# A change to a kernel

A Trainium2 kernel in raw Bass. Each change is traced through the code before it is run; then its result is given, and at the end why.

## The inputs

From the reference program:

~~~python
kernel_name = 'mk_gnn_ffn_d4_gnn_r16_c24d12'
~~~

The reference program's inputs, by name, type and shape:

~~~text
x: float32 [3125, 256]
src: int32 [53125]
dst: int32 [53125]
edge_attr_64: float32 [53125, 64]
edge_weight: float32 [53125]
L0_gnn_W: float32 [256, 256]
L0_gnn_b: float32 [256]
L0_gnn_a_src: float32 [1, 8, 32]
L0_gnn_a_trg: float32 [1, 8, 32]
L0_ffn_Wr: float32 [256, 8]
L0_ffn_br: float32 [8]
L0_ffn_W1: float32 [8, 256, 512]
L0_ffn_b1: float32 [8, 512]
L0_ffn_W2: float32 [8, 512, 256]
L0_ffn_b2: float32 [8, 256]
L0_ffn_gamma: float32 [256]
L0_ffn_beta: float32 [256]
L1_gnn_weight: float32 [256, 256]
L1_ffn_router_w1: float32 [256, 128]
L1_ffn_router_b1: float32 [128]
L1_ffn_router_w2: float32 [128, 6]
L1_ffn_router_b2: float32 [6]
L1_ffn_expert_w1: float32 [6, 256, 256]
L1_ffn_expert_b1: float32 [6, 256]
L1_ffn_expert_w2: float32 [6, 256, 256]
L1_ffn_expert_b2: float32 [6, 256]
L1_ffn_expert_w3: float32 [6, 256, 256]
L1_ffn_expert_b3: float32 [6, 256]
L2_gnn_W1: float32 [256, 256]
L2_gnn_b1: float32 [256]
L2_gnn_W2: float32 [256, 256]
L2_gnn_b2: float32 [256]
L2_gnn_W3: float32 [256, 256]
L2_gnn_b3: float32 [256]
L2_ffn_router_w: float32 [32, 256]
L2_ffn_router_b: float32 [32]
L2_ffn_W1: float32 [32, 256, 64]
L2_ffn_b1: float32 [32, 64]
L2_ffn_W2: float32 [32, 64, 256]
L2_ffn_b2: float32 [32, 256]
L3_gnn_W1: float32 [320, 256]
L3_gnn_b1: float32 [256]
L3_gnn_W2: float32 [256, 256]
L3_gnn_b2: float32 [256]
L3_gnn_Wg: float32 [320, 256]
L3_gnn_bg: float32 [256]
L3_gnn_gamma: float32 [256]
L3_gnn_beta: float32 [256]
L3_ffn_gamma: float32 [256]
L3_ffn_beta: float32 [256]
L3_ffn_Wr: float32 [256, 8]
L3_ffn_br: float32 [8]
L3_ffn_W1: float32 [8, 256, 512]
L3_ffn_b1: float32 [8, 512]
L3_ffn_W2: float32 [8, 512, 256]
L3_ffn_b2: float32 [8, 256]
~~~

## The kernel

This version passes the check below. Parts that the changes do not touch are left out, as marked.

~~~python
from contextlib import ExitStack
import concourse.bass as bass
from concourse import mybir
F32 = mybir.dt.float32
I32 = mybir.dt.int32
ALU = mybir.AluOpType
ACT = mybir.ActivationFunctionType
X = mybir.AxisListType.X
RMAX = bass.bass_isa.ReduceOp.max
P = 128
NT = 25
N = P * NT
REAL = 3125
LASTP = REAL - P * (NT - 1)
EC = 128
NCH = 416
ER = 4
D = 256
KD = D // 128
RING = 5
LOT = 8
GR = 16
AL = 6
HEADS, HF = 8, 32
# ... lines 25 to 29 left out
RUN = NCH
# ... lines 31 to 33 left out
CWID = 7 * P
# ... lines 35 to 41 stand in the diff
        self.base = 0
    def at(self, n):
        return n + self.base
    def passed(self, n):
        self.base += n
class Signals:
    def __init__(self, sig):
        self.loaded = sig("loaded")
        self.chain = sig("chain")
        self.act_step = sig("act_step")
        self.pe_step = sig("pe_step")
        self.pool_step = sig("pool_step")
# ... lines 54 to 57 left out
        self.turned = sig("turned")
        self.evicted = sig("evicted")
        self.xn_copied = sig("xn_copied")
        self.stored = sig("stored")
        self.used = sig("used")
        self.one_hot = sig("one_hot")
        self.agg_ready = sig("agg_ready")
# ... lines 65 to 83 left out
        self.var_ready = sig("var_ready")
        self.sd_ready = sig("sd_ready")
        self.scaled = sig("scaled")
# ... lines 87 to 89 left out
        self.steps = steps
        self.count = 0
# ... lines 92 to 96 left out
class Carver:
    def __init__(self, flat):
        self.flat = flat
        self.used = 0
    def take(self, partitions, columns):
        self.used += columns
        return self.flat[0:partitions, self.used - columns:self.used]
# ... lines 104 to 110 left out
def build_in(nc, io, out, ctx):
    def sb(name, shape, dt=F32, c=ctx):
        return c.enter_context(nc.sbuf_tensor(name, shape, dt))
    def sig(name):
        return Signal(ctx.enter_context(nc.semaphore(name)))
    xres = sb("xres", [P, NT, D])
    xn = sb("xn", [P, NT, D])
    featT = sb("featT", [128, KD, N + EC])
    stage = sb("stage", [128, RING, 512])
    ident = sb("ident", [128, 128])
    iota = sb("iota", [EC, EC])
# ... lines 122 to 124 left out
    ew = sb("ew", [EC, NCH])
# ... lines 126 to 129 left out
    ps = ctx.enter_context(nc.psum_tensor("ps", [128, 8, 512], F32))
# ... lines 131 to 138 left out
    gath = [sig(f"gathered{j}") for j in range(AL * ER)]
    tgt_in = [sig(f"targets{h}") for h in range(AL)]
    row_in = [sig(f"target_rows{h}") for h in range(AL)]
    store = [sig(f"row_store{j}") for j in range(RING)]
    wload = [sig(f"weights{e}") for e in range(8)]
# ... lines 144 to 149 left out
    def hold_pool(s, count):
        hold(nc.gpsimd, nc.gpsimd, g.gate_pool, s, count)
    def hold_pe(s, count):
        hold(nc.tensor, nc.tensor, g.gate_pe, s, count)
# ... lines 154 to 159 left out
    def dram(name, shape):
        return nc.dram_tensor(name, shape, F32).ap()
    t_att = dram("t_att", [N, AROW])
    t_tgt = dram("t_tgt", [N + EC, 2 * HEADS])
    t_row = dram("t_row", [N, D])
    t_dst = dram("t_dst", [128, RUN])
    t_cells = dram("t_cells", [N * CW + 128 * RUN, 1])
    t_count = t_cells[0:N * CW, :].rearrange("(s w) a -> s (w a)", w=CW)
# ... lines 168 to 175 stand in the diff
        k, j = merges[m]
# ... lines 177 to 189 left out
        found = keys[:, len(merges) % 2, 0:RUN]
# ... lines 191 to 206 left out
    marked = []
# ... lines 208 to 221 left out
        def _(pool):
            count_edges(pool, many)
            if seen[0] == RUN and not looped:
                looped.append(True)
                add_loops(pool)
    def normalize(tag, src, gamma=None, beta=None, to_xn=False, to_featT=False, table=None, scale=None, add_to_x=False, count=0):
# ... lines 228 to 353 left out
    NLOT = NT // RING
    def lot_of(i):
        return range(RING * i, RING * (i + 1))
    def moments(chain, i, src):
        lot = slice(RING * i, RING * (i + 1))
# ... lines 359 to 370 left out
        lot = slice(RING * i, RING * (i + 1))
# ... lines 372 to 374 left out
    def scales(dve, chain, i, done, offset=True, by=None):
        lot = slice(RING * i, RING * (i + 1))
# ... lines 377 to 383 left out
        if offset:
            nc.vector.scalar_tensor_tensor(nb, mean, -1.0, rstd, ALU.mult, ALU.mult).then_inc(g.scaled.sem, 1)
    def row_of(act, t, src, lots_done):
# ... lines 387 to 392 stand in the diff
            pe.wait_ge(g.evicted.sem, g.evicted.at(t - 1))
# ... lines 394 to 399 left out
    def tiles(load, turn_weights, pe_ops, dve_ops, per, sp_rows=None, feat=featT, extra=False, count=0):
        NL = len(load)
# ... lines 402 to 555 left out
                    def link(ins):
                        after(mark(ins))
# ... lines 558 to 743 left out
    def att_pass(own, hst, shift, top, sums, zeros):
        LOTS = AL
# ... lines 746 to 761 left out
                def _(pool):
                    gathers(pool, t_att, rows, R, g.msg_done)
# ... lines 764 to 889 left out
        g.chain.passed(4 * NL + 6), g.added.passed(3 + NCH), g.evicted.passed(NL)
        for s in (g.msg_done, g.agg_ready):
# ... lines 892 to 911 stand in the diff
                        for j in range(ER):
                            nc.vector.tensor_scalar(hot[:, ER * h + j, :], iota[:], dloc[:, bass.ds(ER * m + j, 1)],
                                                    weight[:, bass.ds(ER * m + j, 1)], ALU.is_equal, ALU.mult).then_inc(g.one_hot.sem, 1)
                    def add(m, i, h, first):
                        for j, b in enumerate(starts(dve, nc.vector, m)):
                            n = ER * m + j
                            dve.wait_ge(g.agg_ready.sem, g.agg_ready.at(n + 1))
                            dve.wait_ge(g.added.sem, g.added.at(1 + n))
# ... lines 920 to 933 stand in the diff
                        pe.wait_ge(gath[j].sem, gath[j].at(16 * i + 16))
                        pe.wait_ge(g.one_hot.sem, g.one_hot.at(n + 1))
# ... lines 936 to 943 left out
                    with pe.Fori(1, NCH // GR) as i:
                        for j in range(GR):
                            body(GR * i + j, i, j, False)
                    for j in range(NCH % GR):
# ... lines 948 to 954 stand in the diff
# ... lines 955 to 982 left out
                def _(pool):
                    nc.gpsimd.partition_all_reduce(top[:, 1, 0:1], top[:, 0, 0:1], EC, RMAX).then_inc(g.pool_step.sem, 1)
                @block.vector
                def _(dve):
                    nc.vector.tensor_tensor(flat(own), flat(own), flat(shift), ALU.subtract).then_inc(g.chain.sem, 1)
                @block.scalar
                def _(act):
                    act.wait_ge(g.chain.sem, g.chain.at(1))
                    nc.scalar.activation(flat(own), flat(own), ACT.Exp)
                    act.wait_ge(g.pool_step.sem, g.pool_step.at(1))
                    nc.scalar.activation(flat(shift), flat(shift), ACT.Exp, bias=top[0:P, 1, 0:1], scale=-1.0).then_inc(g.act_step.sem, 1)
                @block.vector
                def _(dve):
                    dve.wait_ge(g.act_step.sem, g.act_step.at(1))
                    nc.vector.scalar_tensor_tensor(flat(shift), flat(shift), 1e-10, flat(own), ALU.mult, ALU.add)
# ... lines 998 to 1001 left out
                def _(dve):
                    nc.vector.tensor_scalar(deg[:, 1, :], deg[:, 0, :], 1.0, None, ALU.add).then_inc(g.chain.sem, 1)
                    dve.wait_ge(g.act_step.sem, g.act_step.at(1))
                    nc.vector.reciprocal(dinv[:], deg[:, 0, :]).then_inc(g.chain.sem, 1)
                @block.scalar
                def _(act):
                    act.wait_ge(g.chain.sem, g.chain.at(1))
                    nc.scalar.activation(deg[:, 0, :], deg[:, 1, :], ACT.Sqrt).then_inc(g.act_step.sem, 1)
            g.chain.passed(2), g.act_step.passed(1)
    def finish_sums(rw1, rb1, rw2, rb2, rh, L, E, iota_e, many):
        RH = 128
        AB, ABANKS, ZB, HB, LB = 0, 3, 3, 5, 7
        NL = 5
        AHEAD = 2 * RING
        with ExitStack() as c:
            w = sb("fs_w", [128, KD, D], F32, c)
            with nc.Block() as block:
                @block.gpsimd
                def _(pool):
                    nc.gpsimd.iota(iota_e[:], [[1, 32]], base=0, channel_multiplier=0, allow_small_or_imprecise_dtypes=True)
                    count_edges(pool, many)
                @block.sync
                def _(sp):
                    sp.dma_start(w[:], halves(io["L1_gnn_weight"])).then_inc(g.loaded.sem, 16)
                    sp.dma_start(rw1[:], halves(io["L1_ffn_router_w1"])).then_inc(g.loaded.sem, 16)
                    sp.dma_start(rw2[:], io["L1_ffn_router_w2"]).then_inc(g.loaded.sem, 16)
# ... lines 1028 to 1033 stand in the diff
                        if t >= ABANKS:
# ... lines 1035 to 1037 left out
                        mm.then_inc(g.agg_ready.sem, 1)
# ... lines 1039 to 1101 left out
    def convolutions():
# ... lines 1103 to 1106 left out
        with ExitStack() as c:
# ... lines 1108 to 1133 left out
            with nc.Block() as block:
                @block.gpsimd
                def _(pool):
                    nc.gpsimd.iota(own_head[:], [[1, N]], base=0, channel_multiplier=0, allow_small_or_imprecise_dtypes=True).then_inc(g.pool_step.sem, 1)
# ... lines 1138 to 1256 left out
                def _(dve):
# ... lines 1258 to 1264 left out
                    for l in range(LAYERS):
                        for q, (t0, nt) in enumerate(QUARTERS):
                            for i in range(nt):
# ... lines 1268 to 1275 left out
                                else:
                                    nc.vector.tensor_tensor(xres[:, t, :], xres[:, t, :], h[:, n % 4, :], ALU.add).then_inc(g.chain.sem, 1)
        for n, sem in enumerate(wload):
            sem.passed(16 * ((LOADS * LAYERS - n + CR - 1) // CR))
        g.used.passed(LOADS * LAYERS), g.loaded.passed(32 * LAYERS), g.turned.passed(4 * LAYERS), g.pe_step.passed(4 * LAYERS)
# ... lines 1281 to 1309 stand in the diff
                    for j in range(RING):
                        sp.wait_ge(store[j].sem, store[j].at(16 * NLOT))
# ... lines 1312 to 1327 left out
                def _(dve):
                    chain = Chain(dve, g.chain)
                    def biased(t):
                        if t >= RING:
# ... lines 1332 to 1344 stand in the diff
                        scales(dve, chain, i, i)
                    for t in range(RING * (NLOT - 2), NT):
# ... lines 1347 to 1357 left out
        g.chain.passed(marked.pop()), g.loaded.passed(16 * NL), g.used.passed(NT), g.hid_done.passed(NT), g.hid_ready.passed(NT)
# ... lines 1359 to 1366 stand in the diff
        with ExitStack() as c:
# ... lines 1368 to 1374 left out
            pre = sb("eg_pre", [EC, GE, 2 * D], F32, c)
# ... lines 1376 to 1380 left out
                def _(pool):
                    gathers(pool, t_edge, rows, GE, g.gpre_done)
# ... lines 1383 to 1488 left out
    def finish_gated(gcol, bcol, wr, br, L, E, iota_e):
        with ExitStack() as c:
# ... lines 1491 to 1494 left out
            with nc.Block() as block:
                @block.sync
                def _(sp):
# ... lines 1498 to 1500 left out
                    sp.dma_start(br, io["L3_ffn_br"].partition_broadcast(P)).then_inc(g.loaded.sem, 16)
# ... lines 1502 to 1507 stand in the diff
                    pool.wait_ge(g.loaded.sem, g.loaded.at(16 * NL))
                    for i in range(NLOT):
                        x = xres[:, RING * i:RING * (i + 1), :]
                        nc.gpsimd.tensor_tensor(x, x, gb[:, 1:2, :].to_broadcast([P, RING, D]), ALU.add).then_inc(g.pool_step.sem, 1)
# ... lines 1512 to 1581 left out
    def choose(L, T, E, softmaxes, picks, iota_e, work, load_scale=None, index_out=None, pw=None, many=0):
# ... lines 1583 to 1594 left out
                def link(ins):
                    count[0] += 1
                    ins.then_inc(ch.sem, 1)
                    dve.wait_ge(ch.sem, ch.at(count[0]))
# ... lines 1599 to 1647 left out
            def _(act):
                for at, ap in marks:
                    act.wait_ge(ch.sem, ch.at(at))
                    nc.scalar.activation(ap, ap, ACT.Exp).then_inc(g.act_step.sem, 1)
# ... lines 1652 to 1655 left out
            def _(pool):
                nc.gpsimd.iota(iota_e[:], [[1, 32]], base=0, channel_multiplier=0, allow_small_or_imprecise_dtypes=True)
    def norm_route(raw, w, bias, L, E, iota_e):
# ... lines 1659 to 1661 left out
        with nc.Block() as block:
            @block.gpsimd
            def _(pool):
                nc.gpsimd.iota(iota_e[:], [[1, 32]], base=0, channel_multiplier=0, allow_small_or_imprecise_dtypes=True)
            @block.sync
# ... lines 1667 to 1672 stand in the diff
# ... lines 1673 to 1707 left out
            def _(act):
                deviation(act, 0, 0)
                for i in range(NLOT):
                    if i + 1 < NLOT:
                        deviation(act, i + 1, i + 1)
                    for t in lot_of(i):
                        turned_row(act, t, ZB)
        g.chain.passed(marked.pop()), g.loaded.passed(32), g.pe_step.passed(1), g.staged.passed(1), g.y_ready.passed(1)
        g.xn_copied.passed(NT), g.turned.passed(NT), g.evicted.passed(NT), g.var_ready.passed(NLOT), g.sd_ready.passed(NLOT)
    def two_experts(w1, b1, w2, bias, acc):
        E, F = 2, 4
# ... lines 1719 to 1778 left out
# ... lines 1779 to 1786 stand in the diff
# ... lines 1787 to 1793 left out
# ... lines 1794 to 1816 stand in the diff
                    pe.wait_ge(g.pool_step.sem, g.pool_step.at(1))
                    for q, (t0, t1) in enumerate(halves_):
# ... lines 1819 to 1824 stand in the diff
                        count[0] += 1
                        ins.then_inc(g.chain.sem, 1)
                        dve.wait_ge(g.chain.sem, g.chain.at(count[0]))
# ... lines 1828 to 1861 left out
                    link(nc.vector.tensor_tensor(run[r], run[r], te[:].unsqueeze(1).to_broadcast([P, NT, E]), ALU.add))
# ... lines 1863 to 1871 stand in the diff
        cut = Carver(featT[:].rearrange("p k n -> p (k n)"))
        xd = stage[0:P].rearrange("p r c -> p (r c)")[:, 0:RI * D].rearrange("p (r d) -> p r d", r=RI)
        inT = [cut.take(128, R * P * ((w[0] + 127) // 128)).rearrange("p (r k t) -> p r k t", r=R, t=P) for w in layers]
        pre = [cut.take(P, R * w[1]).rearrange("p (r d) -> p r d", r=R) for w in layers]
# ... lines 1876 to 1887 left out
        turned = [g.turned, g.pre_ready, g.hid_ready]
        in_ready = [g.evicted, g.relu_done, g.hid_done]
# ... lines 1890 to 1913 stand in the diff
            def _(pe):
                pe.wait_ge(g.loaded.sem, g.loaded.at(16 * LD))
                def turn(l):
# ... lines 1917 to 1923 stand in the diff
                            hold_pe(in_ready[l], n)
# ... lines 1925 to 1983 left out
        for q in (turned, in_ready, product, biased):
            for l in range(NLAY):
                q[l].passed(TS)
# ... lines 1987 to 2055 stand in the diff
                    marked.append(chain.count)
                @block.scalar
                def _(act):
                    for i in range(NLOT):
# ... lines 2060 to 2068 stand in the diff
        with ExitStack() as c:
# ... lines 2070 to 2073 left out
            pw = sb("f0_pw", [P, 2, 1], F32, c)
            iota_e = sb("f0_iota", [P, 32], F32, c)
            work = sb("f0_work", [P, 6 * E + 4], F32, c)
# ... lines 2077 to 2086 left out
                def _(sp):
                    sp.dma_start(wr[:], halves(io["L0_ffn_Wr"])).then_inc(g.loaded.sem, 16)
                    sp.dma_start(br[:], io["L0_ffn_br"].partition_broadcast(P)).then_inc(g.loaded.sem, 16)
# ... lines 2090 to 2099 left out
                def _(pe):
                    pe.wait_ge(g.loaded.sem, g.loaded.at(32))
                    pe.wait_ge(g.chain.sem, g.chain.at(3))
                    for k in range(KD):
                        mm = nc.tensor.matmul(ps[0:P, 0, 0:E], mean[:, k, 0:P], wr[:, k, :], start=(k == 0), stop=(k == KD - 1))
                    mm.then_inc(g.turned.sem, 1)
# ... lines 2106 to 2118 left out
                def _(pe):
                    for j in range(2):
                        pe.wait_ge(wload[j].sem, wload[j].at(64))
                        mm = nc.tensor.transpose(ps[:, 0, 4 * j:4 * j + 4], b1rows[:, j, :], ident[0:4, 0:4])
                    mm.then_inc(g.turned.sem, 1)
# ... lines 2124 to 2138 left out
    def ffn1():
        E, RH = 6, 128
# ... lines 2141 to 2147 stand in the diff
                rw1 = sb("f1_rw1", [128, KD, RH], F32, c2)
# ... lines 2149 to 2153 left out
                work = featT[0:P].rearrange("p k n -> p (k n)")
# ... lines 2155 to 2159 left out
            loads = []
# ... lines 2161 to 2176 stand in the diff
                raw = sb("f2_rw", [E, D], F32, c2)
# ... lines 2178 to 2181 left out
                work = featT[0:P].rearrange("p k n -> p (k n)")
# ... lines 2183 to 2189 left out
            loads = [(w1[:].rearrange("p e k h -> p (e k) h"), io["L2_ffn_W1"].rearrange("e (k p) h -> p (e k) h", p=128)),
# ... lines 2191 to 2202 stand in the diff
        with ExitStack() as c:
# ... lines 2204 to 2210 stand in the diff
                wr = sb("f3_wr", [128, KD, E], F32, c2)
# ... lines 2212 to 2214 left out
                work = featT[0:P].rearrange("p k n -> p (k n)")
# ... lines 2216 to 2221 left out
            loads = [(w1[:].rearrange("p e k f -> p (e k) f"), io["L3_ffn_W1"].rearrange("e (k p) f -> p (e k) f", p=128)),
# ... lines 2223 to 2233 stand in the diff
            own = sb("own", [P, NT, HEADS], F32, c)
# ... lines 2235 to 2241 left out
    stages = [
# ... lines 2243 to 2249 stand in the diff
        edge_gated,
# ... lines 2251 to 2261 left out
def kernel(**inputs):
# ... lines 2263 to 2269 left out
    for name in _INS:
# ... lines 2271 to 2279 left out
        io[name] = nc.dram_tensor("in_" + name, a.shape, _mybir.dt.from_np(a.dtype), kind="ExternalInput").ap()
    for name in ("src", "dst"):
        a = _np.ascontiguousarray(arrays["in_" + name].T.reshape(128, RUN))
        arrays[f"in_{name}_run"] = a
        io[name + "_run"] = nc.dram_tensor(f"in_{name}_run", a.shape, _mybir.dt.from_np(a.dtype), kind="ExternalInput").ap()
# ... lines 2285 to 2288 left out
~~~

## The check

Each version is built for the chip and then run in the instruction-level simulator with its race detector on. The run must end, and the outputs must be finite and agree with the reference within bounds. A version can fail by a data race, a semaphore race, a deadlock, NaN or inf, wrong values, a read of memory that it has not written, or a refusal by the build. The simulator fills memory that was never written with NaN and refuses most reads of bytes that still belong to an earlier tile.

## Change 1, to the kernel above

~~~diff
--- before.py
+++ after.py
@@ -35,7 +35,8 @@
 ZC = CW // 8
 SORT = 512
 EARLY_CLEARS = 8
-SUM_COUNTS = 30
+YR = 5
+SUM_COUNTS = 60
 class Signal:
     def __init__(self, sem):
         self.sem = sem
@@ -168,8 +169,7 @@
     t_diag = t_cells[0:N * (CW + 1), :].rearrange("(i w) a -> i (w a)", w=CW + 1)[:, 0:1]
     t_edge = dram("t_edge", [N, 2 * D])
     TSMAX = max(2 * NT + 8, NT + 32) - 1
-    t_disp = dram("t_disp", [TSMAX * P, D])
-    t_back = dram("t_back", [TSMAX * P, D])
+    t_back = dram("t_back", [2 * N + TSMAX * P, D])
     merges = [(k, k >> i) for k in (2 << e for e in range(SORT.bit_length() - 1)) for i in range(1, k.bit_length())]
     looped = []
     def sort_step(dve, keys, m):
@@ -387,6 +387,10 @@
         if t % RING == 0:
             act.wait_ge(g.scaled.sem, g.scaled.at(lots_done + 1))
         nc.scalar.activation(xn[:, t, :], src(t), ACT.Identity, bias=small[:, 6, t:t + 1], scale=small[:, 5, t:t + 1]).then_inc(g.xn_copied.sem, 1)
+    def store_rows(sp):
+        for t in range(NT):
+            sp.wait_ge(g.xn_copied.sem, g.xn_copied.at(t + 1))
+            sp.dma_start(t_row[P * t:P * (t + 1), :], xn[:, t, :]).then_inc(store[t % RING].sem, 16)
     def turn_row(pe, t, bank):
         pe.wait_ge(g.xn_copied.sem, g.xn_copied.at(t + 1))
         if t >= 2:
@@ -892,20 +896,18 @@
             s.passed(NCH)
         for s in (g.turned, g.tile_ready, g.gate_done, g.act_step, g.one_hot):
             s.passed(NL)
-    def edge_pass(tag, table, weight, clear):
+    def edge_pass(tag, table, weight):
         with ExitStack() as c:
             rows = sb(tag + "_rows", [EC, GR, D], F32, c)
             hot = sb(tag + "_hot", [EC, GR, EC], F32, c)
             NL, LOTS = NCH // ER, GR // ER
             BANKS = 8
-            ZF = -(-TSMAX // (2 * RING))
             with nc.Block() as block:
                 @block.gpsimd
                 def _(pool):
                     gathers(pool, table, rows, GR, g.agg_ready)
                 @block.vector
                 def _(dve):
-                    nc.vector.memset(stage[:], 0.0).then_inc(g.act_step.sem, 1)
                     nc.vector.memset(featT[:], 0.0).then_inc(g.added.sem, 1)
                     dve.wait_ge(g.added.sem, g.added.at(1))
                     def one_hots(m, i, h, first):
@@ -920,14 +922,6 @@
                             f = featT[:, :, bass.ds(b, EC)]
                             nc.vector.tensor_tensor(f, f, ps[:, (ER * h + j) % BANKS, 0:KD * EC].rearrange("p (k t) -> p k t", k=KD), ALU.add).then_inc(g.added.sem, 1)
                     steps(dve, NL, LOTS, [(LOTS - 1, one_hots), (0, add)])
-                @block.sync
-                def _(sp):
-                    sp.wait_ge(g.act_step.sem, g.act_step.at(1))
-                    for t in range(0, TSMAX, 2 * RING):
-                        k = min(2 * RING, TSMAX - t)
-                        sp.dma_start(clear[t * P:(t + k) * P, :].rearrange("(k p) d -> p k d", p=P),
-                                     stage[0:P].rearrange("p r (a d) -> p (r a) d", d=D)[:, 0:k, :]).then_inc(g.loaded.sem, 16)
-                    sp.wait_ge(g.loaded.sem, g.loaded.at(16 * ZF))
                 @block.tensor
                 def _(pe):
                     def body(n, i, j, first):
@@ -948,7 +942,6 @@
                         body(NCH - NCH % GR + j, NCH // GR, j, False)
         gathers_passed(GR)
         g.agg_ready.passed(NCH), g.one_hot.passed(NCH), g.added.passed(1 + NCH)
-        g.act_step.passed(1), g.loaded.passed(16 * ZF)
     def turn_back(extra_rows):
         def pe_ops(j, x):
             for k in range(KD):
@@ -1028,6 +1021,7 @@
                     sp.dma_start(rb2[:], io["L1_ffn_router_b2"].partition_broadcast(P)).then_inc(g.loaded.sem, 16)
                     with nc.allow_non_contiguous_dma(reason="128 numbers"):
                         sp.dma_start(rb1[:], io["L1_ffn_router_b1"].rearrange("(p a) -> p a", a=1)).then_inc(g.loaded.sem, 16)
+                    store_rows(sp)
                 @block.tensor
                 def _(pe):
                     def weigh(t):
@@ -1281,29 +1275,23 @@
         g.pool_step.passed(1), g.gate_done.passed(2), g.core_ready.passed(LAYERS), g.relu_done.passed(2 * LAYERS)
         g.agg_ready.passed(4 * NQ * LAYERS), g.evicted.passed(4 * NQ * LAYERS)
         g.y_ready.passed(NT * LAYERS), g.chain.passed(2 * NT * LAYERS)
-    def collect_and_project(slot, TS):
+    def collect_and_project():
         with ExitStack() as c:
-            y = sb("cp_y", [P, GR, D], F32, c)
+            y = sb("cp_y", [P, YR, RING, D], F32, c)
             w = sb("cp_w", [128, KD, 2 * D], F32, c)
             b = sb("cp_b", [P, 2 * D], F32, c)
             h = sb("cp_h", [P, RING, 2 * D], F32, c)
             ZB, HB, HBANKS = 0, 2, 6
             NL = 4
             with nc.Block() as block:
-                @block.gpsimd
-                def _(pool):
-                    for t in range(NT):
-                        j = t % GR
-                        if t >= GR:
-                            pool.wait_ge(g.used.sem, g.used.at(t - GR + 1))
-                        nc.gpsimd.indirect_dma_start(out=y[:, j, :], out_offset=None, in_=t_back[0:TS * P, :],
-                                                     in_offset=bass.IndirectOffsetOnAxis(ap=slot[:, 0, t:t + 1], axis=0)).then_inc(gath[j].sem, 16)
                 @block.sync
                 def _(sp):
+                    load_back(sp, y, 1, range(0, 1))
                     sp.dma_start(w[:, :, 0:D], halves(io["L3_gnn_W1"][0:D, :])).then_inc(g.loaded.sem, 16)
                     sp.dma_start(w[:, :, D:2 * D], halves(io["L3_gnn_Wg"][0:D, :])).then_inc(g.loaded.sem, 16)
                     sp.dma_start(b[:, 0:D], io["L3_gnn_b1"].partition_broadcast(P)).then_inc(g.loaded.sem, 16)
                     sp.dma_start(b[:, D:2 * D], io["L3_gnn_bg"].partition_broadcast(P)).then_inc(g.loaded.sem, 16)
+                    load_back(sp, y, 1, range(1, NLOT))
                     for t in range(NT):
                         sp.wait_ge(g.hid_done.sem, g.hid_done.at(t + 1))
                         sp.dma_start(t_edge[P * t:P * (t + 1), :], h[:, t % RING, :]).then_inc(store[t % RING].sem, 16)
@@ -1332,13 +1320,14 @@
                             dve.wait_ge(store[t % RING].sem, store[t % RING].at(16 * (t // RING)))
                         dve.wait_ge(g.hid_ready.sem, g.hid_ready.at(t + 1))
                         nc.vector.tensor_tensor(h[:, t % RING, :], ps[:, HB + t % HBANKS, :], b[:], ALU.add).then_inc(g.hid_done.sem, 1)
-                    dve.wait_ge(g.loaded.sem, g.loaded.at(16 * NL))
                     for i in range(NLOT):
-                        for t in lot_of(i):
-                            dve.wait_ge(gath[t % GR].sem, gath[t % GR].at(16 * (t // GR + 1)))
-                            nc.vector.scalar_tensor_tensor(xres[:, t, :], y[:, t % GR, :], 0.0, xres[:, t, :], ALU.max, ALU.add).then_inc(g.used.sem, 1)
+                        dve.wait_ge(wload[i % YR].sem, wload[i % YR].at(16 * (i // YR + 1)))
+                        for j, t in enumerate(lot_of(i)):
+                            nc.vector.scalar_tensor_tensor(xres[:, t, :], y[:, i % YR, j, :], 0.0, xres[:, t, :], ALU.max, ALU.add).then_inc(g.used.sem, 1)
                         dve.wait_ge(g.used.sem, g.used.at(RING * (i + 1)))
                         moments(chain, i, lambda t: xres[:, t, :])
+                        if i == 2:
+                            dve.wait_ge(g.loaded.sem, g.loaded.at(16 * NL))
                         if i >= 2:
                             for t in lot_of(i - 2):
                                 biased(t)
@@ -1359,8 +1348,7 @@
         g.xn_copied.passed(NT), g.turned.passed(NT), g.evicted.passed(NT), g.var_ready.passed(NLOT), g.sd_ready.passed(NLOT), g.scaled.passed(NLOT)
         for s in store:
             s.passed(16 * NLOT)
-        for j in range(GR):
-            gath[j].passed(16 * ((NT - j + GR - 1) // GR))
+        load_back_passed(1)
     def edge_gated():
         DE = 64
         GE = 2 * ER
@@ -1502,6 +1490,7 @@
                     with nc.allow_non_contiguous_dma(reason="512 numbers"):
                         sp.dma_start(gcol[:], io["L3_ffn_gamma"].rearrange("(k p) -> p k", p=128)).then_inc(g.loaded.sem, 16)
                         sp.dma_start(bcol[:], io["L3_ffn_beta"].rearrange("(k p) -> p k", p=128)).then_inc(g.loaded.sem, 16)
+                    store_rows(sp)
                 @block.gpsimd
                 def _(pool):
                     nc.gpsimd.iota(iota_e[:], [[1, 32]], base=0, channel_multiplier=0, allow_small_or_imprecise_dtypes=True)
@@ -1667,6 +1656,7 @@
             def _(sp):
                 sp.dma_start(raw, io["L2_ffn_router_w"]).then_inc(g.loaded.sem, 16)
                 sp.dma_start(bias, io["L2_ffn_router_b"].partition_broadcast(P)).then_inc(g.loaded.sem, 16)
+                store_rows(sp)
             @block.tensor
             def _(pe):
                 pe.wait_ge(g.loaded.sem, g.loaded.at(32))
@@ -1779,8 +1769,9 @@
         for s in (g.hid_ready, g.hid_done):
             s.passed(F * E * (NB + (1 if NT % BT else 0)))
         g.y_ready.passed(NT), g.y_done.passed(NT), g.staged.passed(NT)
-    def dispatch(tag, E, picks, work, slot, expert, leads, TS, loads, many=0):
+    def dispatch(tag, E, picks, work, take_row, put_row, expert, leads, TS, loads, many=0):
         halves_ = ((0, 13), (13, NT))
+        HOT = 10
         with ExitStack() as c:
             upper = sb(tag + "_upper", [P, P], F32, c)
             by_tile = lambda k: work[:, k * NT * E:(k + 1) * NT * E].rearrange("p (t e) -> p t e", e=E)
@@ -1794,23 +1785,33 @@
             pos = sb(tag + "_pos", [P, picks, NT], F32, c)
             ecmp = stage[0:1].rearrange("p r c -> p (r c)")[:, 0:TS * E].rearrange("p (s e) -> p s e", e=E)
             ef = sb(tag + "_ef", [1, TS], F32, c)
+            tile_i = sb(tag + "_tile_i", [P, picks, NT], I32, c)
+            tile_f = sb(tag + "_tile_f", [P, picks, NT], F32, c)
+            ids = sb(tag + "_ids", [P, picks, NT], F32, c)
+            spare = sb(tag + "_spare", [P, TS], F32, c)
+            back = sb(tag + "_back", [P, 3, TS], F32, c)
+            pairs = NT * picks
+            lots = [range(m, min(m + HOT, pairs)) for m in range(0, pairs, HOT)]
+            cut = Carver(featT[:].rearrange("p k n -> p (k n)"))
+            by_slot_hot = cut.take(P, 2 * HOT * P).rearrange("p (q m s) -> p q m s", q=2, s=P)
+            by_tile_hot = cut.take(P, pairs * TS).rearrange("p (m s) -> p m s", s=TS)
+            flat = lambda ap: ap[:].rearrange("p k t -> p (k t)")
+            IB = 4
             count = [0]
             with nc.Block() as block:
                 @block.sync
                 def _(sp):
                     for d, s in loads:
                         sp.dma_start(d, s).then_inc(g.loaded.sem, 16)
+                    for s in store:
+                        sp.wait_ge(s.sem, s.at(16 * NLOT))
                 @block.gpsimd
                 def _(pool):
                     nc.gpsimd.affine_select(out=upper[:], in_=ones[0:P, 0:P], pattern=[[1, P]], compare_op=ALU.is_gt, fill=0.0,
                                             base=0, channel_multiplier=-1).then_inc(g.pool_step.sem, 1)
+                    nc.gpsimd.iota(ids[:], [[N, picks], [P, NT]], base=1, channel_multiplier=1, allow_small_or_imprecise_dtypes=True)
+                    nc.gpsimd.iota(spare[:], [[P, TS]], base=picks * N + 1, channel_multiplier=1, allow_small_or_imprecise_dtypes=True).then_inc(g.pool_step.sem, 1)
                     count_edges(pool, many)
-                    pool.wait_ge(g.turned.sem, g.turned.at(2))
-                    for t in range(NT):
-                        for k in range(picks):
-                            nc.gpsimd.indirect_dma_start(out=t_disp[0:TS * P, :], out_offset=bass.IndirectOffsetOnAxis(ap=slot[:, k, t:t + 1], axis=0),
-                                                         in_=xn[:, t, :], in_offset=None).then_inc(g.stored.sem, 16)
-                    pool.wait_ge(g.stored.sem, g.stored.at(16 * NT * picks))
                 @block.tensor
                 def _(pe):
                     pe.wait_ge(g.chain.sem, g.chain.at(1))
@@ -1819,6 +1820,11 @@
                         nc.tensor.matmul(ps[0:P, q, 0:(t1 - t0) * E], upper[:], a[:, t0:t1, :].rearrange("p t e -> p (t e)"), start=True, stop=True)
                         mm = nc.tensor.matmul(ps[0:P, 2 + q, 0:(t1 - t0) * E], ones[0:P, 0:P], a[:, t0:t1, :].rearrange("p t e -> p (t e)"), start=True, stop=True)
                     mm.then_inc(g.turned.sem, 1)
+                    for q, lot in enumerate(lots):
+                        pe.wait_ge(g.one_hot.sem, g.one_hot.at(lot.stop + q + 1))
+                        for m in lot:
+                            mm = nc.tensor.matmul(ps[:, IB, 0:TS], by_slot_hot[:, q % 2, m % HOT, :], by_tile_hot[:, m, :], start=(m == 0), stop=(m == pairs - 1))
+                        mm.then_inc(g.agg_ready.sem, 1)
                 @block.vector
                 def _(dve):
                     def link(ins):
@@ -1863,9 +1869,33 @@
                     for k in range(picks):
                         link(nc.vector.tensor_tensor(run[1 - r], run[r], hot(k), ALU.mult))
                         link(nc.vector.tensor_reduce(pos[:, k, :], run[1 - r], X, ALU.add))
-                    nc.vector.tensor_copy(slot[:], pos[:]).then_inc(g.turned.sem, 1)
-            g.chain.passed(count[0]), g.turned.passed(2), g.pool_step.passed(1), g.stored.passed(16 * NT * picks)
-    def expert_tiles(E, TS, expert, leads, LD, layers, per_tile=0, affine=None):
+                    link(nc.vector.tensor_copy(tile_i[:], pos[:]))
+                    link(nc.vector.tensor_scalar(tile_i[:], tile_i[:], P.bit_length() - 1, None, ALU.logical_shift_right))
+                    link(nc.vector.tensor_copy(tile_f[:], tile_i[:]))
+                    link(nc.vector.scalar_tensor_tensor(pos[:], tile_f[:], -float(P), pos[:], ALU.mult, ALU.add))
+                    dve.wait_ge(g.pool_step.sem, g.pool_step.at(2))
+                    for q, lot in enumerate(lots):
+                        if q >= 2:
+                            dve.wait_ge(g.agg_ready.sem, g.agg_ready.at(q - 1))
+                        nc.vector.tensor_tensor(by_slot_hot[:, q % 2, 0:len(lot), :], iota[:].unsqueeze(1).to_broadcast([P, len(lot), P]),
+                                                flat(pos)[:, lot.start:lot.stop].unsqueeze(2).to_broadcast([P, len(lot), P]), ALU.is_equal).then_inc(g.one_hot.sem, 1)
+                        for m in lot:
+                            nc.vector.tensor_scalar(by_tile_hot[:, m, :], iota[:, 0:TS], flat(tile_f)[:, m:m + 1], flat(ids)[:, m:m + 1], ALU.is_equal, ALU.mult).then_inc(g.one_hot.sem, 1)
+                    dve.wait_ge(g.agg_ready.sem, g.agg_ready.at(len(lots)))
+                    found, fixed, free = (back[:, q, :] for q in range(3))
+                    link(nc.vector.tensor_copy(found, ps[:, IB, 0:TS]))
+                    link(nc.vector.scalar_tensor_tensor(free, found, 0.0, spare[:], ALU.is_equal, ALU.mult))
+                    link(nc.vector.scalar_tensor_tensor(free, found, -1.0, free, ALU.add, ALU.add))
+                    link(nc.vector.tensor_copy(put_row[:], free))
+                    if picks == 2:
+                        link(nc.vector.tensor_scalar(fixed, found, float(N), -float(N), ALU.is_gt, ALU.mult))
+                        link(nc.vector.tensor_tensor(found, found, fixed, ALU.add))
+                    link(nc.vector.tensor_scalar(found, found, -1.0, 0.0, ALU.add, ALU.max))
+                    nc.vector.tensor_copy(take_row[:], found)
+            g.chain.passed(count[0]), g.turned.passed(1), g.pool_step.passed(2), g.one_hot.passed(pairs + len(lots)), g.agg_ready.passed(len(lots))
+            for s in store:
+                s.passed(16 * NLOT)
+    def expert_tiles(E, TS, take_row, put_row, expert, leads, LD, layers, per_tile=0, affine=None):
         NLAY = len(layers)
         R = 4
         RI = LOT
@@ -1890,24 +1920,26 @@
         product = [g.tile_ready, g.core_ready, g.y_ready]
         biased = [g.staged, g.msg_done, g.y_done]
         with nc.Block() as block:
-            @block.sync
-            def _(sp):
-                def rows_in(n, i, j, first):
-                    if not first:
-                        sp.wait_ge(turned[0].sem, turned[0].at(n - RI + 1))
-                    sp.dma_start(xd[:, j, :], t_disp[bass.ds(P * n, P), :]).then_inc(wload[j].sem, 16)
-                steps(sp, TS, RI, [(0, rows_in)])
             @block.gpsimd
             def _(pool):
-                def rows_out(n, i, j, first):
-                    hold_pool(biased[NLAY - 1], n + 1)
-                    pool.dma_start(t_back[bass.ds(P * n, P), :], pre[-1][:, j, :]).then_inc(gath[j].sem, 16)
-                if per_tile:
-                    for n in range(TS):
-                        rows_out(n, n // R, n % R, n < R)
-                        count_edges(pool, per_tile + (1 if n % 6 == 0 else 0))
-                else:
-                    steps(pool, TS, R, [(0, rows_out)])
+                def rows_in(n):
+                    j = n % RI
+                    if n >= RI:
+                        pool.wait_ge(turned[0].sem, turned[0].at(n - RI + 1))
+                    nc.gpsimd.indirect_dma_start(out=xd[:, j, :], out_offset=None, in_=t_row,
+                                                 in_offset=bass.IndirectOffsetOnAxis(ap=take_row[:, n:n + 1], axis=0)).then_inc(gath[R + j].sem, 16)
+                def rows_out(n):
+                    pool.wait_ge(biased[NLAY - 1].sem, biased[NLAY - 1].at(n + 1))
+                    nc.gpsimd.indirect_dma_start(out=t_back, out_offset=bass.IndirectOffsetOnAxis(ap=put_row[:, n:n + 1], axis=0),
+                                                 in_=pre[-1][:, n % R, :], in_offset=None).then_inc(gath[n % R].sem, 16)
+                for n in range(min(RI, TS)):
+                    rows_in(n)
+                for n in range(TS):
+                    if per_tile and n % per_tile == 0:
+                        count_edges(pool, 1)
+                    rows_out(n)
+                    if n + RI < TS:
+                        rows_in(n + RI)
                 for j in range(R):
                     pool.wait_ge(gath[j].sem, gath[j].at(16 * ((TS - j + R - 1) // R)))
             @block.tensor
@@ -1917,7 +1949,7 @@
                     wide = layers[l][0]
                     def f(n, i, j, first):
                         if l == 0:
-                            hold_pe(wload[j], 16 * (i + 1))
+                            hold_pe(gath[R + j], 16 * (i + 1))
                         else:
                             hold_pe(biased[l - 1], n + 1)
                         if not (first and j == 0):
@@ -1987,69 +2019,55 @@
         for j in range(R):
             gath[j].passed(16 * ((TS - j + R - 1) // R))
         for j in range(RI):
-            wload[j].passed(16 * ((TS - j + RI - 1) // RI))
-    def collect(tag, picks, slot, pw, TS, result=None):
+            gath[R + j].passed(16 * ((TS - j + RI - 1) // RI))
+    def load_back(sp, y, picks, lots=range(NLOT)):
+        for n in range(lots.start * picks, lots.stop * picks):
+            i, k = n // picks, n % picks
+            if n >= YR:
+                sp.wait_ge(g.used.sem, g.used.at(RING * (n - YR + 1)))
+            sp.dma_start(y[:, n % YR, :, :], t_back[k * N + P * RING * i:k * N + P * RING * (i + 1), :].rearrange("(t p) d -> p t d", p=P)).then_inc(wload[n % YR].sem, 16)
+    def load_back_passed(picks):
+        for j in range(YR):
+            wload[j].passed(16 * ((NLOT * picks - j + YR - 1) // YR))
+    def add_back(dve, i, y, pw):
+        for k in range(2):
+            n = 2 * i + k
+            dve.wait_ge(wload[n % YR].sem, wload[n % YR].at(16 * (n // YR + 1)))
+            if k > 0:
+                dve.wait_ge(g.used.sem, g.used.at(RING * n))
+            for j, t in enumerate(lot_of(i)):
+                nc.vector.scalar_tensor_tensor(xres[:, t, :], y[:, n % YR, j, :], pw[:, k, t:t + 1], xres[:, t, :], ALU.mult, ALU.add).then_inc(g.used.sem, 1)
+    def collect(pw, result):
+        y = xn[:].rearrange("p (q j) d -> p q j d", j=RING)
+        with nc.Block() as block:
+            @block.sync
+            def _(sp):
+                load_back(sp, y, 2)
+                for i in range(NLOT):
+                    sp.wait_ge(g.used.sem, g.used.at(2 * RING * (i + 1)))
+                    sp.dma_start(result[i * RING * P:(i + 1) * RING * P, :].rearrange("(t p) d -> p t d", p=P), xres[:, RING * i:RING * (i + 1), :]).then_inc(g.loaded.sem, 16)
+                sp.wait_ge(g.loaded.sem, g.loaded.at(16 * NLOT))
+            @block.vector
+            def _(dve):
+                for i in range(NLOT):
+                    add_back(dve, i, y, pw)
+        g.used.passed(2 * NT), g.loaded.passed(16 * NLOT), load_back_passed(2)
+    def collect_and_norm(pw):
         with ExitStack() as c:
-            y = sb(tag + "_y", [P, GR, D], F32, c)
-            total = NT * picks
-            with nc.Block() as block:
-                @block.gpsimd
-                def _(pool):
-                    for n in range(total):
-                        t, k, j = n // picks, n % picks, n % GR
-                        if n >= GR:
-                            pool.wait_ge(g.used.sem, g.used.at(n - GR + 1))
-                        nc.gpsimd.indirect_dma_start(out=y[:, j, :], out_offset=None, in_=t_back[0:TS * P, :],
-                                                     in_offset=bass.IndirectOffsetOnAxis(ap=slot[:, k, t:t + 1], axis=0)).then_inc(gath[j].sem, 16)
-                @block.vector
-                def _(dve):
-                    for n in range(total):
-                        t, k, j = n // picks, n % picks, n % GR
-                        dve.wait_ge(gath[j].sem, gath[j].at(16 * (n // GR + 1)))
-                        if k > 0:
-                            dve.wait_ge(g.used.sem, g.used.at(n))
-                        if pw is not None:
-                            ins = nc.vector.scalar_tensor_tensor(xres[:, t, :], y[:, j, :], pw[:, k, t:t + 1], xres[:, t, :], ALU.mult, ALU.add)
-                        else:
-                            ins = nc.vector.scalar_tensor_tensor(xres[:, t, :], y[:, j, :], 0.0, xres[:, t, :], ALU.max, ALU.add)
-                        ins.then_inc(g.used.sem, 1)
-                if result is not None:
-                    @block.sync
-                    def _(sp):
-                        for t in range(0, NT, RING):
-                            sp.wait_ge(g.used.sem, g.used.at((t + RING) * picks))
-                            sp.dma_start(result[t * P:(t + RING) * P, :].rearrange("(t p) d -> p t d", p=P), xres[:, t:t + RING, :]).then_inc(g.loaded.sem, 16)
-                        sp.wait_ge(g.loaded.sem, g.loaded.at(16 * NT // RING))
-        g.used.passed(total)
-        if result is not None:
-            g.loaded.passed(16 * NT // RING)
-        for j in range(GR):
-            gath[j].passed(16 * ((total - j + GR - 1) // GR))
-    def collect_and_norm(slot, pw, TS):
-        total = 2 * NT
-        with ExitStack() as c:
-            y = sb("cn_y", [P, GR, D], F32, c)
+            y = sb("cn_y", [P, YR, RING, D], F32, c)
             with nc.Block() as block:
                 @block.gpsimd
                 def _(pool):
                     count_edges(pool, RUN)
                     add_loops(pool)
-                    for n in range(total):
-                        t, k, j = n // 2, n % 2, n % GR
-                        if n >= GR:
-                            pool.wait_ge(g.used.sem, g.used.at(n - GR + 1))
-                        nc.gpsimd.indirect_dma_start(out=y[:, j, :], out_offset=None, in_=t_back[0:TS * P, :],
-                                                     in_offset=bass.IndirectOffsetOnAxis(ap=slot[:, k, t:t + 1], axis=0)).then_inc(gath[j].sem, 16)
+                @block.sync
+                def _(sp):
+                    load_back(sp, y, 2)
                 @block.vector
                 def _(dve):
                     chain = Chain(dve, g.chain)
                     for i in range(NLOT):
-                        for n in range(2 * RING * i, 2 * RING * (i + 1)):
-                            t, k, j = n // 2, n % 2, n % GR
-                            dve.wait_ge(gath[j].sem, gath[j].at(16 * (n // GR + 1)))
-                            if k > 0:
-                                dve.wait_ge(g.used.sem, g.used.at(n))
-                            nc.vector.scalar_tensor_tensor(xres[:, t, :], y[:, j, :], pw[:, k, t:t + 1], xres[:, t, :], ALU.mult, ALU.add).then_inc(g.used.sem, 1)
+                        add_back(dve, i, y, pw)
                         dve.wait_ge(g.used.sem, g.used.at(2 * RING * (i + 1)))
                         moments(chain, i, lambda t: xres[:, t, :])
                         scales(dve, chain, i, i, by=dinv)
@@ -2060,9 +2078,8 @@
                         deviation(act, i, i)
                         for t in lot_of(i):
                             row_of(act, t, lambda t: xres[:, t, :], i)
-        g.chain.passed(marked.pop()), g.used.passed(total), g.xn_copied.passed(NT), g.var_ready.passed(NLOT), g.sd_ready.passed(NLOT), g.scaled.passed(NLOT)
-        for j in range(GR):
-            gath[j].passed(16 * ((total - j + GR - 1) // GR))
+        g.chain.passed(marked.pop()), g.used.passed(2 * NT), load_back_passed(2)
+        g.xn_copied.passed(NT), g.var_ready.passed(NLOT), g.sd_ready.passed(NLOT), g.scaled.passed(NLOT)
     def ffn0():
         E = 8
         CAP = float(-((-REAL * 5) // (4 * E)))
@@ -2141,7 +2158,8 @@
         TS = 2 * NT + E - 1
         with ExitStack() as c:
             pw = sb("f1_pw", [P, 2, NT], F32, c)
-            slot = sb("f1_slot", [P, 2, NT], I32, c)
+            take_row = sb("f1_take", [P, TS], I32, c)
+            put_row = sb("f1_put", [P, TS], I32, c)
             leads = [2 * l for l in reversed(range(3))]
             expert = sb("f1_expert", [1, 3, -(-TS // LOT) * LOT], I32, c)
             with ExitStack() as c2:
@@ -2161,16 +2179,17 @@
             for i in range(3):
                 loads.append((w[i][:].rearrange("p e k f -> p (e k) f"), io[f"L1_ffn_expert_w{i + 1}"].rearrange("e (k p) f -> p (e k) f", p=128)))
                 loads.append((b[i][:].rearrange("p e f -> p (e f)"), io[f"L1_ffn_expert_b{i + 1}"].rearrange("e f -> (e f)").partition_broadcast(128)))
-            dispatch("f1d", E, 2, work, slot, expert, leads, TS, loads, many=15)
-            expert_tiles(E, TS, expert, leads, len(loads),
+            dispatch("f1d", E, 2, work, take_row, put_row, expert, leads, TS, loads, many=36)
+            expert_tiles(E, TS, take_row, put_row, expert, leads, len(loads),
                          [(D, D, (lambda i: lambda e, k: w[i][:, bass.ds(e, 1), k, :].rearrange("p a f -> p (a f)"))(i),
                            (lambda i: lambda e: one_row(b[i], e))(i), ACT.Copy if i == 0 else ACT.Relu) for i in range(3)], per_tile=2)
-            collect_and_norm(slot, pw, TS)
+            collect_and_norm(pw)
     def ffn2():
         E, H = 32, 64
         TS = NT + E - 1
         with ExitStack() as c:
-            slot = sb("f2_slot", [P, 1, NT], I32, c)
+            take_row = sb("f2_take", [P, TS], I32, c)
+            put_row = sb("f2_put", [P, TS], I32, c)
             leads = [2 * l for l in reversed(range(2))]
             expert = sb("f2_expert", [1, 2, -(-TS // LOT) * LOT], I32, c)
             with ExitStack() as c2:
@@ -2191,12 +2210,12 @@
                      (w2[:], io["L2_ffn_W2"].rearrange("e h d -> h e d")),
                      (b1[:].rearrange("p e h -> p (e h)"), io["L2_ffn_b1"].rearrange("e h -> (e h)").partition_broadcast(128)),
                      (b2[:].rearrange("p e d -> p (e d)"), io["L2_ffn_b2"].rearrange("e d -> (e d)").partition_broadcast(128))]
-            dispatch("f2d", E, 1, work, slot, expert, leads, TS, loads)
-            expert_tiles(E, TS, expert, leads, len(loads),
+            dispatch("f2d", E, 1, work, take_row, put_row, expert, leads, TS, loads)
+            expert_tiles(E, TS, take_row, put_row, expert, leads, len(loads),
                          [(D, H, lambda e, k: w1[:, bass.ds(e, 1), k, :].rearrange("p a h -> p (a h)"), lambda e: one_row(b1, e), ACT.Copy),
                           (H, D, lambda e, k: w2[:, bass.ds(e, 1), :].rearrange("p a d -> p (a d)"), lambda e: one_row(b2, e), ACT.Relu)])
             weights.close()
-            collect_and_project(slot, TS)
+            collect_and_project()
     def ffn3():
         E, H = 8, 512
         TS = 2 * NT + E - 1
@@ -2204,7 +2223,8 @@
             gcol = sb("f3_gcol", [128, KD], F32, c)
             bcol = sb("f3_bcol", [128, KD], F32, c)
             pw = sb("f3_pw", [P, 2, NT], F32, c)
-            slot = sb("f3_slot", [P, 2, NT], I32, c)
+            take_row = sb("f3_take", [P, TS], I32, c)
+            put_row = sb("f3_put", [P, TS], I32, c)
             leads = [2 * l for l in reversed(range(2))]
             expert = sb("f3_expert", [1, 2, -(-TS // LOT) * LOT], I32, c)
             with ExitStack() as c2:
@@ -2223,11 +2243,11 @@
                      (w2[:].rearrange("p e k f -> p (e k) f"), io["L3_ffn_W2"].rearrange("e (k p) f -> p (e k) f", p=128)),
                      (b1[:].rearrange("p e f -> p (e f)"), io["L3_ffn_b1"].rearrange("e f -> (e f)").partition_broadcast(128)),
                      (b2[:].rearrange("p e f -> p (e f)"), io["L3_ffn_b2"].rearrange("e f -> (e f)").partition_broadcast(128))]
-            dispatch("f3d", E, 2, work, slot, expert, leads, TS, loads)
-            expert_tiles(E, TS, expert, leads, len(loads),
+            dispatch("f3d", E, 2, work, take_row, put_row, expert, leads, TS, loads)
+            expert_tiles(E, TS, take_row, put_row, expert, leads, len(loads),
                          [(D, H, lambda e, k: w1[:, bass.ds(e, 1), k, :].rearrange("p a f -> p (a f)"), lambda e: one_row(b1, e), ACT.Copy),
                           (H, D, lambda e, k: w2[:, bass.ds(e, 1), k, :].rearrange("p a f -> p (a f)"), lambda e: one_row(b2, e), ACT.Gelu)], affine=(gcol, bcol))
-            collect("f3c", 2, slot, pw, TS, result=out)
+            collect(pw, out)
     def attention():
         with ExitStack() as c:
             hst = sb("hst", [P, NT, 2 * HEADS], F32, c)
@@ -2243,7 +2263,7 @@
         attention,
         lambda: (normalize("n1", xres, to_xn=True, to_featT=True, count=18), ffn0(),
                  normalize("n2", xn, gamma=io["L0_ffn_gamma"], beta=io["L0_ffn_beta"], add_to_x=True, count=32)),
-        lambda: (normalize("n3", xres, table=t_row, count=24), edge_pass("sum", t_row, weight=ew, clear=t_disp)),
+        lambda: (normalize("n3", xres, table=t_row, count=24), edge_pass("sum", t_row, weight=ew)),
         ffn1,
         lambda: (convolutions(), early.close()),
         ffn2,
~~~

### Trace

1. The diff, in order.
   - Constants: `YR = 5`, `SUM_COUNTS` 30 to 60.
   - DRAM: `t_disp` goes; `t_back` becomes `2*N + TSMAX*P` rows.
   - `store_rows`: `xn` to `t_row` on the `store` semaphores, called in `finish_sums`, `finish_gated`, `norm_route`.
   - `edge_pass`: stage memset and clearing DMAs go, with `act_step` and `loaded` counts.
   - `collect_and_project`: indirect gathers become `load_back` on `wload`; `loaded` wait moves to `i == 2`.
   - `dispatch`: scatter replaced by one-hot matmuls into bank 4 giving `take_row`, `put_row`; hot tables cut from `featT`.
   - `expert_tiles`: gather from `t_row`, scatter into `t_back`, both on Pool, `gath[4..11]` and `gath[0..3]`.
   - `collect`, `collect_and_norm`: plain loads; call sites follow.

2. `store_rows`. Tile t waits `xn_copied.at(t + 1)`, then increments `store[t % RING]`. Tiles 0, 5, 10, 15, 20 give `store[0]` 80 = 16 * NLOT. Do any stores remain in flight when `xn` or `t_row` is reused? `dispatch` on SP waits `s.at(16 * NLOT)` for all five and only then does `s.passed(16 * NLOT)`. The Trainium skill says the full count means all the data has landed. The gathers of `t_row` come in the next block. `collect_and_norm` rewrites `xn`, and `collect` loads into it, later still. Closed by that wait.

3. `edge_pass`. The memset of `stage` raised `act_step` by 1 and the clears raised `loaded` by 16*ZF; the removed `passed` line names exactly those. The `added` line stays at 1 + NCH. Did anything need the zeros? Empty slots used to read zeros from `t_disp`; now they take row 0 of `t_row`, which is written. Their results go to spare rows, so the values do not matter.

4. Index arithmetic in `dispatch`. `ids[p,k,t] = k*N + 128*t + p + 1`, from 1 to 6400. `tile_i` is `pos >> 7` (`P.bit_length() - 1` = 7), and `pos` becomes `pos - 128*tile`. Row s, column c of bank 4 receives the sum over p and m of `(low == s) * (tile == c) * id`, thus the id of the one pair in slot 128c + s, or 0. Pair m = k*NT + t matches the flattened `pos`, `tile_f` and `ids`.
   For id 1: free = 0 + 1 - 1 = row 0. For id 3201 with two picks: put row 3200, take 3201 - 3200 - 1 = 0. Id 3200 is not above N, so take 3199. Empty: put `picks*N + 1 + 128c + p - 1`, take max(-1, 0) = 0. Greatest put row is 6400 + 57*128 - 1 = 13695; `TSMAX` = max(58, 57) - 1 = 57, so `t_back` has 13696 rows. Put rows are unique, as the Trainium skill demands for a scatter. All integers are exact in fp32.

5. Does `featT` hold both `work` and the hot tables? Yes: `work = featT[0:P]...`, and `cut` starts at column 0. Columns needed: 2*10*128 = 2560, plus 50*57 = 2850 for ffn3, 5410 of 2*(3200+128) = 6656; ffn1 needs 5310 and ffn2 3960. Does `by_slot_hot` overwrite live `work`? Its last printed readers are the `hot(k)` products and the reduce into `pos`, each under `link`, which waits. PE's reads of `a` end with `mm.then_inc(g.turned.sem, 1)`; the DVE positions are made from those products and the wait lies in the omitted lines. After that `tile_i`, `tile_f`, `pos`, `ids` are read, all separate allocations. No live data is lost in the printed lines.

6. Semaphores of the matmul loop. Lot 0 increments `one_hot` 1 + 10 = 11; PE waits 10 + 0 + 1 = 11. Lot 2: 33, waits 30 + 2 + 1 = 33. Lot 4: 55 = `pairs + len(lots)`. For one pick, lots of 10, 10, 5 end at 28 = 25 + 3. DVE at q = 2 waits `agg_ready` 1, the finish of lot 0, before reusing half 0; at q = 4, 3, the finish of lot 2. Banks 0 to 3 carry the earlier sums, 4 this one; `start=(m == 0)` opens it and DVE reads it only after the last lot.
   `pool_step.at(2)` is raised by the `spare` iota, after the `ids` iota. Is `ids` finished then? GPSIMD is FIFO per core, and completion needs all eight cores, so each has finished its share of `ids`. PE's wait for 1 concerns the first increment from the same queue.
   Operand legality: both pointer scalars are fp32; the shift runs on int32; Pool touches no PSUM. These hold.

7. Pool in `expert_tiles`. It issues rows 0 to 7, then `rows_out(0)`, `rows_in(8)`, and so on. Before `rows_out(n)` waits, inputs through n + 7 are issued. Can PE need a later input before finishing n? `leads` is [4, 2, 0], so layer 0 leads the last by 4; the exact step offsets are in omitted lines. A transpose one or two tiles further ahead is 6, still below 7. `rows_in(n + 8)` waits `turned` n + 1, already implied by `biased` n + 1. No cycle appears.
   `gath[R + j]` counts 16*(i + 1), as PE awaits; each new load follows the transpose of the prior tenant. At TS = 55, j = 7 gets n = 7..47, six loads: 96, and the passed formula gives (55 - 7 + 7)//8 = 6. R + RI = 12 semaphores of 24 exist. `xd` uses 2048 of 2560 columns. The closing drain of `gath[0..3]` precedes the readers of `t_back`.

8. `load_back`, two picks: n = 0..9. Load 5 waits `used` 5, load 9 waits 25. `add_back` n waits `wload[n % 5]` at 16 or 32; k = 1 waits `used` 5n, ordering it after the first add to the same rows. Slot reuse is thus ordered. Are all rows of `t_back[0:2*N]` written? Each pair with a slot puts its row; the old collect also gathered a slot for every tile and partition. Provided all 128 partitions own distinct slots (the masks are omitted), coverage is full.
   In `collect`, `xn` viewed as 5 by 5 tiles fits `YR`. SP issues the loads before the stores, but the loads wait only on DVE, which waits only on loads. No cycle.

9. `collect_and_project`. One pick, five loads, no ring wait. DVE reads `b` first at `i == 2`, behind the moved `loaded` wait. Does PE read `w` behind its own wait? Those lines are left out. `biased` is the only printed reader that needed the DVE wait, but if PE depended on it through the chain, a race would follow. This remains the open point.

10. Edge counts: `SUM_COUNTS` 60, `many=36`, and 28 single counts over 55 tiles; `count_edges(pool, RUN)` finishes the remainder in `collect_and_norm`. Space: `y` rings grow from 16 KiB to 25 KiB; `collect` avoids the allocation by using `xn`. The totals of ffn1 cannot be formed from printed lines.

11. Weighing: no printed line fails. The riskiest new access is the hot tables laid over `work` in `featT`, closed by `link` on the last reduces. What remains is PE's wait in step 9 and the space of `cn_y`, both unseen. The forecast is a pass.

Verdict before the run: it passes the check (chance of passing: 79 in 100).

### Result

The version passed the check.

## Why change 1 passed

A near version deadlocked:

~~~text
DeadlockException: Deadlock detected!
simulate(): machine quiescent with 17 timeline(s) still parked — deadlock:
  core 0 I-21975: parked on SemWait { wait: SyncWait { sync_type: semaphore, id: 113, ant_name: Some("used"), wait_mode: sem_ge_imm, wait_value: Some(370), wait_reg: None }, receive_overhead_ns: 0 }
  core 0 I-22038: parked on SemWait { wait: SyncWait { sync_type: semaphore, id: 100, ant_name: Some("loaded"), wait_mode: sem_ge_imm, wait_value: Some(560), wait_reg: None }, receive_overhead_ns: 12 }
[cut]
~~~

From that version to this one (the hunks that bear on the fault; 2 others are left out):

~~~diff
--- before.py
+++ after.py
@@ -36,5 +36,5 @@
 SORT = 512
 EARLY_CLEARS = 8
-YR = 4
+YR = 5
 SUM_COUNTS = 60
 class Signal:
@@ -1287,9 +1287,10 @@
                 @block.sync
                 def _(sp):
-                    load_back(sp, y, 1)
+                    load_back(sp, y, 1, range(0, 1))
                     sp.dma_start(w[:, :, 0:D], halves(io["L3_gnn_W1"][0:D, :])).then_inc(g.loaded.sem, 16)
                     sp.dma_start(w[:, :, D:2 * D], halves(io["L3_gnn_Wg"][0:D, :])).then_inc(g.loaded.sem, 16)
                     sp.dma_start(b[:, 0:D], io["L3_gnn_b1"].partition_broadcast(P)).then_inc(g.loaded.sem, 16)
                     sp.dma_start(b[:, D:2 * D], io["L3_gnn_bg"].partition_broadcast(P)).then_inc(g.loaded.sem, 16)
+                    load_back(sp, y, 1, range(1, NLOT))
                     for t in range(NT):
                         sp.wait_ge(g.hid_done.sem, g.hid_done.at(t + 1))
@@ -1320,5 +1321,4 @@
                         dve.wait_ge(g.hid_ready.sem, g.hid_ready.at(t + 1))
                         nc.vector.tensor_tensor(h[:, t % RING, :], ps[:, HB + t % HBANKS, :], b[:], ALU.add).then_inc(g.hid_done.sem, 1)
-                    dve.wait_ge(g.loaded.sem, g.loaded.at(16 * NL))
                     for i in range(NLOT):
                         dve.wait_ge(wload[i % YR].sem, wload[i % YR].at(16 * (i // YR + 1)))
@@ -1327,4 +1327,6 @@
                         dve.wait_ge(g.used.sem, g.used.at(RING * (i + 1)))
                         moments(chain, i, lambda t: xres[:, t, :])
+                        if i == 2:
+                            dve.wait_ge(g.loaded.sem, g.loaded.at(16 * NL))
                         if i >= 2:
                             for t in lot_of(i - 2):
@@ -2019,6 +2021,6 @@
         for j in range(RI):
             gath[R + j].passed(16 * ((TS - j + RI - 1) // RI))
-    def load_back(sp, y, picks):
-        for n in range(NLOT * picks):
+    def load_back(sp, y, picks, lots=range(NLOT)):
+        for n in range(lots.start * picks, lots.stop * picks):
             i, k = n // picks, n % picks
             if n >= YR:
~~~

The easiest place to break was the start of `collect_and_project`, where the ring wait in `load_back` meets the wait for the weights. In the near version `YR = 4`, so the fifth load (n = 4) ran `sp.wait_ge(g.used.sem, g.used.at(RING * (n - YR + 1)))`, relative count 5. That wait stood in SP's queue before the four `w` and `b` loads that raise `loaded`. DVE ran `dve.wait_ge(g.loaded.sem, g.loaded.at(16 * NL))` before its first add, the only thing that raises `used` there. SP waited for DVE and DVE for SP. The message's two parked waits, `used` 370 and `loaded` 560, are likely this pair; it names neither engine nor block, and the bases cannot be formed from the printed lines.

The passing version cuts the cycle in three places. `YR = 5` makes `if n >= YR` false for n = 0 to 4. The weight loads come after only `range(0, 1)`. DVE asks for `loaded` only at `i == 2`, after it has added lots 0 to 2. By the code each of the three alone suffices; none was run alone.

The rule is from the code: an engine's waits block the later instructions of its own queue, so a wait must not stand ahead of a DMA that its partner awaits before raising the semaphore waited for.

On a chip. No chip run of this version is shown, and a pass in the simulator leaves that open.

The trace in hindsight. The forecast was right. Step 9 decided it: "One pick, five loads, no ring wait" is one of the three cuts that each remove the near version's cycle, and its `i == 2` reading is correct. It did not name the cycle between SP's `used` wait and DVE's `loaded` wait, and step 11 put the greater risk on the `featT` overlay.

Step 3's "Empty slots used to read zeros" is exact for `ffn1` only: the one `clear=t_disp` call ran before it, so in `ffn2` and `ffn3` an empty slot could read a row left by an earlier dispatch.

Steps 5, 7, 8 and 9 leaned on left-out lines: the wait before the sums, the layer offsets ("one or two tiles further ahead" is a guess), the masks, and PE's wait for `w`. The pass settles that the space sufficed and, in the simulator only, that PE's read of `w` raced nothing and that the Pool order did not deadlock.

To carry over. When loads through a ring share a queue with loads that the ring's consumer waits for, compare the ring's depth with the number of loads, and check that no ring wait is issued before a DMA whose completion the consumer needs in order to free the first slot.
